# Half-tile handoff of the high and low adjacency parts between ScalarE, VectorE and TensorE in the two-operand pairs

A Trainium2 kernel in raw Bass, reviewed for correctness before it was run.

## The reference

~~~python
import numpy as np
import jax
import jax.numpy as jnp
def _softmax(x, axis=-1):
    return jax.nn.softmax(x, axis=axis)
def _gelu(x):
    return jax.nn.gelu(x, approximate=True)
def _silu(x):
    return jax.nn.silu(x)
def _sigmoid(x):
    return jax.nn.sigmoid(x)
def _layernorm(x, axis=-1, eps=1e-5):
    m = jnp.mean(x, axis=axis, keepdims=True)
    v = jnp.var(x, axis=axis, keepdims=True)
    return (x - m) / jnp.sqrt(v + eps)
def _scatter_add(tgt, idx, src, axis=0):
    return tgt.at[idx].add(src)
def _segment_sum(src, seg, n):
    return jax.ops.segment_sum(src, seg, n)
kernel_name = 'mk_adj_resnorm_d4_adj_64_e7ca5b'
def setup_inputs(seed: int = 0):
    np.random.seed(seed)
    _w = jnp.asarray
    def _rec_inputs():
        import jax
        import jax.numpy as jnp
        _gk = jax.random.key(seed)
        x = -0.000929 + 1 * jax.random.normal(jax.random.fold_in(_gk, 1), (8192, 64), jnp.float32)
        _a = jax.random.bernoulli(jax.random.fold_in(_gk, 2), 0.00195312, (8192, 8192))
        _a = jnp.logical_or(_a, jnp.eye(8192, dtype=bool))
        _af = _a.astype(jnp.float32)
        _af = _af * jax.random.uniform(jax.random.fold_in(_gk, 3), (8192, 8192), jnp.float32, 0.05, 1)
        adj = _af
        return x, adj
    x, adj = _rec_inputs()
    def _L0_gnn_setup():
        import jax, jax.numpy as jnp
        import numpy as np
        N, D, H = (16384, 64, 256)
        GAIN = 0.2
        key = jax.random.key(seed)
        ks = jax.random.split(key, 6)
        X = jax.random.normal(ks[0], (N, D), dtype=jnp.float32)
        t = jax.random.uniform(ks[1], (1,), dtype=jnp.float32)
        Wt = jax.random.uniform(ks[2], (N, N), dtype=jnp.float32)
        B = GAIN * jnp.eye(D, dtype=jnp.float32) + 0.01 * jax.random.normal(ks[3], (D, D), dtype=jnp.float32)
        W1 = jax.random.normal(ks[4], (D + 1, H), dtype=jnp.float32) * (1.0 / np.sqrt(D + 1))
        b1 = jnp.zeros((H,), dtype=jnp.float32)
        W2 = jax.random.normal(ks[5], (H, D), dtype=jnp.float32) * (1.0 / np.sqrt(H))
        b2 = jnp.zeros((D,), dtype=jnp.float32)
        return {'X': X, 't': t, 'Wt': Wt, 'B': B, 'W1': W1, 'b1': b1, 'W2': W2, 'b2': b2}
    _L0_gnn_all = _L0_gnn_setup()
    _L0_gnn_in = {k: v for k, v in _L0_gnn_all.items() if k in ('t', 'B', 'W1', 'b1', 'W2', 'b2', )}
    del _L0_gnn_all
    def _L1_gnn_setup():
        import jax, jax.numpy as jnp
        import numpy as np
        N, F_IN, F_OUT, K = (16384, 64, 64, 3)
        key = jax.random.key(seed)
        k1, k2, k3, k4 = jax.random.split(key, 4)
        x = jax.random.normal(k1, (N, F_IN), dtype=jnp.float32)
        L_tilde = jax.random.normal(k2, (N, N), dtype=jnp.float32) / np.float32(np.sqrt(N))
        stdv = 1.0 / np.sqrt(F_OUT)
        weights = jax.random.uniform(k3, (K + 1, F_IN, F_OUT), dtype=jnp.float32, minval=-stdv, maxval=stdv)
        bias = jax.random.uniform(k4, (F_OUT,), dtype=jnp.float32, minval=-stdv, maxval=stdv)
        return {'x': x, 'L_tilde': L_tilde, 'weights': weights, 'bias': bias}
    _L1_gnn_all = _L1_gnn_setup()
    _L1_gnn_in = {k: v for k, v in _L1_gnn_all.items() if k in ('weights', 'bias', )}
    del _L1_gnn_all
    def _L2_gnn_setup():
        import jax, jax.numpy as jnp
        import numpy as np
        N, D_IN, D_OUT = (16384, 64, 64)
        AVG_DEG = 32.0
        L2_EPS = 1e-12
        key = jax.random.key(seed)
        kx, ka, kw, kb = jax.random.split(key, 4)
        X = jax.random.normal(kx, (N, D_IN), dtype=jnp.float32)
        adj = (jax.random.uniform(ka, (N, N)) < AVG_DEG / N).astype(jnp.float32)
        bound = 1.0 / np.sqrt(2 * D_IN)
        W = jax.random.uniform(kw, (2 * D_IN, D_OUT), dtype=jnp.float32, minval=-bound, maxval=bound)
        b = jax.random.uniform(kb, (D_OUT,), dtype=jnp.float32, minval=-bound, maxval=bound)
        return {'X': X, 'adj': adj, 'W': W, 'b': b}
    _L2_gnn_all = _L2_gnn_setup()
    _L2_gnn_in = {k: v for k, v in _L2_gnn_all.items() if k in ('W', 'b', )}
    del _L2_gnn_all
    def _L3_gnn_setup():
        import jax, jax.numpy as jnp
        import numpy as np
        N, D_IN, D_OUT = (8192, 64, 64)
        MAX_NEIGH = 100
        DECAY = 0.5
        key = jax.random.key(seed)
        k1, k2, k3, k4 = jax.random.split(key, 4)
        stdv = 1.0 / np.sqrt(D_OUT)
        inputs = {'input': jax.random.normal(k1, (N, D_IN), dtype=jnp.float32), 'adj': jax.random.randint(k2, (N, N), 0, 2).astype(jnp.float32), 'weight': jax.random.uniform(k3, (D_IN, D_OUT), minval=-stdv, maxval=stdv, dtype=jnp.float32), 'bias': jax.random.uniform(k4, (D_OUT,), minval=-stdv, maxval=stdv, dtype=jnp.float32)}
        return inputs
    _L3_gnn_all = _L3_gnn_setup()
    _L3_gnn_in = {k: v for k, v in _L3_gnn_all.items() if k in ('weight', 'bias', )}
    del _L3_gnn_all
    return {
        "x": x,
        "adj": adj,
        "L0_gnn_t": _L0_gnn_in["t"],
        "L0_gnn_B": _L0_gnn_in["B"],
        "L0_gnn_W1": _L0_gnn_in["W1"],
        "L0_gnn_b1": _L0_gnn_in["b1"],
        "L0_gnn_W2": _L0_gnn_in["W2"],
        "L0_gnn_b2": _L0_gnn_in["b2"],
        "L1_gnn_weights": _L1_gnn_in["weights"],
        "L1_gnn_bias": _L1_gnn_in["bias"],
        "L2_gnn_W": _L2_gnn_in["W"],
        "L2_gnn_b": _L2_gnn_in["b"],
        "L3_gnn_weight": _L3_gnn_in["weight"],
        "L3_gnn_bias": _L3_gnn_in["bias"],
    }
def reference(x, adj, L0_gnn_t, L0_gnn_B, L0_gnn_W1, L0_gnn_b1, L0_gnn_W2, L0_gnn_b2, L1_gnn_weights, L1_gnn_bias, L2_gnn_W, L2_gnn_b, L3_gnn_weight, L3_gnn_bias):
    import jax
    import jax.numpy as jnp
    def _L0_gnn_ref(X, t, Wt, B, W1, b1, W2, b2):
        import jax, jax.numpy as jnp
        import numpy as np
        N, D, H = (16384, 64, 256)
        GAIN = 0.2
        n = X.shape[0]
        tcol = jnp.broadcast_to(t.reshape(1, 1), (n, 1))
        h = jnp.tanh(jnp.concatenate([X, tcol], axis=1) @ W1 + b1)
        u_intra = h @ W2 + b2
        XB = X @ B.T
        u_comm = Wt @ XB - jnp.sum(Wt, axis=1, keepdims=True) * XB
        return u_intra + u_comm
    def _L1_gnn_ref(x, L_tilde, weights, bias):
        import jax, jax.numpy as jnp
        import numpy as np
        N, F_IN, F_OUT, K = (16384, 64, 64, 3)
        T_prev = x
        out = T_prev @ weights[0]
        T_curr = L_tilde @ x
        out = out + T_curr @ weights[1]
        for k in range(2, K + 1):
            T_next = 2.0 * (L_tilde @ T_curr) - T_prev
            out = out + T_next @ weights[k]
            T_prev, T_curr = (T_curr, T_next)
        return out + bias
    def _L2_gnn_ref(X, adj, W, b):
        import jax, jax.numpy as jnp
        import numpy as np
        N, D_IN, D_OUT = (16384, 64, 64)
        AVG_DEG = 32.0
        L2_EPS = 1e-12
        deg = jnp.clip(jnp.sum(adj, axis=1, keepdims=True) + 1.0, 1.0, None)
        h_neigh = (adj @ X + X) / deg
        concat = jnp.concatenate([X, h_neigh], axis=1)
        z = concat @ W + b
        out = jax.nn.relu(z)
        norm = jnp.linalg.norm(out, axis=1, keepdims=True)
        return out / jnp.maximum(norm, L2_EPS)
    def _L3_gnn_ref(input, adj, weight, bias):
        import jax, jax.numpy as jnp
        import numpy as np
        N, D_IN, D_OUT = (8192, 64, 64)
        MAX_NEIGH = 100
        DECAY = 0.5
        support = input @ weight
        mask = (adj != 0).astype(support.dtype)
        rank = jnp.cumsum(mask, axis=1)
        deg = rank[:, -1:]
        k = jnp.minimum(deg, float(MAX_NEIGH))
        pos = rank - (deg - k)
        w = mask * jnp.where(pos > 0, DECAY ** (k - pos), 0.0)
        out = w @ support + bias
        return out
    x = _layernorm(x + _L0_gnn_ref(x, L0_gnn_t, adj, L0_gnn_B, L0_gnn_W1, L0_gnn_b1, L0_gnn_W2, L0_gnn_b2), axis=-1)
    x = _layernorm(x + _L1_gnn_ref(x, adj, L1_gnn_weights, L1_gnn_bias), axis=-1)
    x = _layernorm(x + _L2_gnn_ref(x, adj, L2_gnn_W, L2_gnn_b), axis=-1)
    x = _layernorm(x + _L3_gnn_ref(x, adj, L3_gnn_weight, L3_gnn_bias), axis=-1)
    return x
_drawn_inputs = setup_inputs
def setup_inputs(seed=0):
    import zlib
    import numpy as np
    out = dict(_drawn_inputs(seed))
    spreads = {'L0_gnn_b1': (0.0, 0.1), 'L0_gnn_b2': (0.0, 0.1)}
    factors = {'L1_gnn_bias': 64.0, 'L2_gnn_b': 5.873}
    for name, (base, spread) in spreads.items():
        noise = np.random.default_rng([zlib.crc32(name.encode()), seed]).standard_normal(out[name].shape)
        drawn = base * np.exp(spread * noise) if base else spread * noise
        out[name] = jnp.asarray(drawn.astype(out[name].dtype))
    for name, factor in factors.items():
        out[name] = (out[name] * factor).astype(out[name].dtype)
    return out
~~~

## The kernel before

This version passed the check below.

Parts that the change does not touch are left out, as marked.

~~~python
import math
from collections import namedtuple
import concourse.bass as bass
from concourse import mybir
from concourse.alu_op_type import AluOpType as ALU
Pair = namedtuple("Pair", "c k r kind I J pr opens closes first_of_block")
def block_of(k, r, NB):
    return NB - 1 - r if k % 2 else r
def sweep_groups(k, NB):
    blocks = [block_of(k, r, NB) for r in range(NB)]
    out = []
    if k == 1:
        for r in range(3):
            out += [("S", r, blocks[r:])] + ([("P", r, blocks[:r])] if r else [])
        order = ("P3 P3 S3 P3 S3 S3 P4 S3 S3 P4 P4 S4 P4 S4 P5 S4 P5 S4 P5 P5 S5 P5 S5 P6 P6 S5 "
                 "P6 P6 P6 P6 S6 P7 P7 P7 S6 P7 P7 P7 P7 S7")
        left = {f"P{r}": blocks[:r] for r in range(3, NB)} | {f"S{r}": blocks[r:] for r in range(3, NB)}
        for name in order.split():
            out.append((name[0], int(name[1:]), left[name][:1]))
            left[name] = left[name][1:]
        assert not any(left.values())
        return out
# ... lines 23 to 30 left out
def graph_layers(nc, at, x_cols, t_col, b_t, w1, w1_t, b1_c, w2, bias_rows, l1_w, l2_w, l3_w,
                 ident, rank_mats, pick, out):
    f32, f32r, bf16 = mybir.dt.float32, mybir.dt.float32r, mybir.dt.bfloat16
    ACT = mybir.ActivationFunctionType
    AX = mybir.AxisListType.X
    P = 128
    D = x_cols.shape[0]
    N = x_cols.shape[1]
    BLK = 1024
    NB = N // BLK
    G = N // P
    Q = BLK // P
    NP = 4
    NR = 7
    NH = 2
    NW = 4
    HALF = 512
    HID = w1.shape[1]
    HC = HID // P
    EPS = 1e-5
    L2_EPS = 1e-12
    CUT = 100
    MARK = 256
    LN2 = math.log(2.0)
    SCALE = float(2 ** (127 - CUT))
# ... lines 56 to 65 left out
    XF, _ = place("XF", [P, G, 2, 2, D], f32, T_at)
    SV, SV_at = place("SV", [P, N], f32)
    O, _ = place("O", [P, G, D], f32)
    raw, raw_at = place("raw", [P, NR, 2, BLK], f32)
    lo, _ = place("lo", [P, NR, 2, BLK], f32r, raw_at)
    hi, _ = place("hi", [P, NH, 2, BLK], f32r)
    UT, UT_at = place("UT", [P, BLK], f32)
    TT, _ = place("TT", [D, BLK], f32, UT_at)
    OT, _ = place("OT", [P, BLK], f32, UT_at)
    ST1, GS_at = place("ST1", [P, Q, 2, D], f32)
    ST = [place("ST0", [P, Q, 2, D], f32, UT_at)[0], ST1]
    TX, _ = place("TX", [D + 1, BLK], f32, GS_at)
# ... lines 78 to 97 left out
    XS, _ = place("XS", [P, BLK], f32r, GS_at)
# ... lines 99 to 103 left out
    RS, _ = place("RS", [P, G], f32)
    RD, _ = place("RD", [P, G], f32)
# ... lines 106 to 110 left out
    S, _ = place("S", [P, G, 2 * D], f32r, SV_at)
    block_bytes = Q * 4 * D * 4
    M, _ = place("M", [P, Q, BLK], bf16, T_at + 6 * block_bytes)
    Wf, _ = place("Wf", [P, NW, BLK], f32r, T_at + 4 * block_bytes)
    assert at_off[0] <= nc.sbuf_usable_end, (at_off, nc.sbuf_usable_end)
    sem = nc.alloc_semaphore
    raw_in = [sem(f"raw_in{s}") for s in range(NR)]
    hi_done, lo_done = sem("hi_done"), sem("lo_done")
    hi_used, pair_done = sem("hi_used"), sem("pair_done")
    sv_act, sv_dve = sem("sv_act"), sem("sv_dve")
    ut_act, ut_dve = sem("ut_act"), sem("ut_dve")
# ... lines 122 to 142 left out
    ACC = [nc.alloc_psum_tensor(f"ACC{a}", [P, BLK], f32) for a in range(2)]
    PSF = nc.alloc_psum_tensor("PSF", [P, Q, P], f32)
    PST = nc.alloc_psum_tensor("PST", [P, BLK], f32)[:]
# ... lines 146 to 158 left out
    for k in range(1, 6):
        for kind, r, blocks in sweep_groups(k, NB):
# ... lines 161 to 165 left out
            for J in blocks:
                for pr in range(NP):
                    pairs.append(Pair(len(pairs), k, r, kind, block_of(k, r, NB), J, pr,
                                      J == whole[0] and pr == 0, J == whole[-1] and pr == NP - 1, pr == 0))
# ... lines 170 to 350 left out
        if k == 1:
            if kind == "P":
                kept = [(sv_act, act_sv["keep", k, r])]
                return kept + [(ut_dve, dve_ut["ut", k, r]) if r < 3 else (ut_act, act_ut["ut", k, r])]
            if r < 3:
                return [(ut_act, act_ut["ut", k, r])]
            return [(ut_dve, dve_ut["ut", k, r]), (ut_act, act_ut["ut_lo", k, r])]
        if kind == "D":
            return [(sv_act, act_sv["diag", k, r])] + ([(sv_dve, dve_sv["diag", k, r])] if r < NB - 1 else [])
        return [(sv_dve, dve_sv["sum", k, r])] + ([(sv_act, act_sv["keep", k, r])] if k < 5 else [])
    held_before, holder = {}, {}
    for key in group_order:
        held_before[key] = holder.get(acc_of[key])
        holder[acc_of[key]] = key
    rank_banks = (ACC[1 - last_acc][:], ACC[last_acc][:])
    out_acc = (PST, PSF_flat)
    with nc.Block() as block:
        @block.sync
        def _(sp):
            for c in range(n_all):
                for b in range(NB):
                    if c == max(b * NP - 6, b):
                        part = cols(block_of(1, b, NB))
                        sp.dma_start(SV[0:D, part], x_cols[:, part]).then_inc(c_x[b], 16)
                if c < n_pairs:
                    I, J, pr = pairs[c].I, pairs[c].J, pairs[c].pr
                else:
                    I, o = divmod(c - n_pairs, NB * NP)
                    J, pr = divmod(NB * NP - 1 - o, NP)
                s, before = c % NR, c - NR
                if 0 <= before < n_pairs:
                    sp.wait_ge(pair_done, before + 1)
                elif before >= n_pairs:
                    sp.wait_ge(half[0], 2 * (before - n_pairs) + 2)
                    sp.wait_ge(half[1], 2 * (before - n_pairs) + 2)
                sp.dma_start(raw[:, s], at[(I * NB + J) * NP + pr].rearrange(
                    "p (s i) -> p s i", s=2)).then_inc(raw_in[s], 16)
        @block.gpsimd
        def _(pool):
            nc.gpsimd.memset(T[:, :, 0, 0, D - 1].bitcast(f32), 1.0).then_inc(pool_chain, 1)
            pool.wait_ge(pool_chain, 1)
            nc.gpsimd.memset(XF[:, :, 0, 1, D - 1], 1.0).then_inc(pool_chain, 1)
            pool.wait_ge(pool_chain, 2)
            nc.gpsimd.memset(T[:, :, 1, 0, D - 1].bitcast(f32), 0.0).then_inc(pool_ready, 1)
            for n, src in enumerate((w1_t, b1_c, t_col)):
                pool.dma_start(hb_sb[:, n, :], src).then_inc(c_hid, 16)
            for lo_p in (0, D):
                pool.dma_start(l1w_sb[lo_p:lo_p + D], l1_w).then_inc(c_rest, 16)
                pool.dma_start(w1_sb[lo_p:lo_p + D], w1).then_inc(c_w, 16)
            pool.dma_start(rank_f[:], rank_mats).then_inc(c_rest, 16)
            pool.dma_start(eye[:], ident).then_inc(c_rest, 16)
            pool.dma_start(pick1[:], pick).then_inc(c_rest, 16)
            pool.dma_start(w2_sb[:], w2).then_inc(c_w, 16)
            pool.wait_ge(h_done, 2 * NB)
            nc.gpsimd.memset(l2w_sb[D:D + 1, D:2 * D], 0.0).then_inc(pool_chain, 1)
            pool.wait_ge(pool_chain, 3)
            for lo_p in (0, D):
                pool.dma_start(l2wb[lo_p:lo_p + D], l2_w[:, D:2 * D]).then_inc(c_late, 16)
            for dst, src in ((l2w_sb[0:D], l2_w), (l3w_sb[:], l3_w), (l2w_sb[D:D + 1, 0:D], bias_rows[0:1, 2, :])):
                pool.dma_start(dst, src).then_inc(c_late, 16)
            for I in range(NB - 1):
                pool.wait_ge(out_ready, I + 1)
                pool.dma_start(out[I], O[:, gs(I), :]).then_inc(out_all, 16)
        @block.scalar
        def _(act):
            roots = [0]
            act.dma_start(cx[:], b_t).then_inc(c_cx, 16)
            act.dma_start(bias[:], bias_rows).then_inc(c_bias, 16)
            def high_part(b):
                act.wait_ge(xb_done, b + 1)
                nc.scalar.copy(T[:, gs(block_of(1, b, NB)), 0, 0, 0:D - 1], PSF[:, :, 0:D - 1]).then_inc(th_done, 1)
            def split_hi(c):
                n = split_no[c]
                act.wait_ge(raw_in[c % NR], 16 * (c // NR + 1))
                if n >= NH:
                    act.wait_ge(hi_used, n - NH + 1)
                    act.wait_ge(lo_done, n - NH + 1)
                nc.scalar.copy(hi[:, n % NH], raw[:, c % NR]).then_inc(hi_done, 1)
            def weights(m):
                act.wait_ge(rank_done, m + 1)
                if m >= NW:
                    act.wait_ge(weigh_done, m - NW + 1)
                nc.scalar.activation(Wf[:, m % NW, :], rank_banks[m % 2], ACT.Exp, scale=-LN2,
                                     bias=w_bias[:, 0:1]).then_inc(wt_done, 1)
            def root():
                roots[0] += 1
                act.wait_ge(var_ready, roots[0])
                nc.scalar.activation(st2[:], st1[:], ACT.Sqrt).then_inc(sd_ready, 1)
            def out_root(part):
                roots[0] += 1
                act.wait_ge(var_ready, roots[0])
                nc.scalar.activation(RD[:, part], RS[:, part], ACT.Sqrt).then_inc(sd_ready, 1)
            def evacuate_out(I):
                act.wait_ge(weigh_done, (I + 1) * G)
                nc.scalar.copy(OT[:], out_acc[I % 2]).then_inc(ot_done, 1)
            def step(what, k, r):
                I, u, v = block_of(k, r, NB), ph(u_slot(k)), ph(1 - u_slot(k))
                if what == "diag":
                    part = v if r < NB - 1 else slice(0, P)
                    act.wait_ge(pair_done, group_end[k, "D", r] + 1)
                    nc.scalar.copy(SV[part, cols(I)], ACC[acc_of[k, "D", r]][part, :]).then_inc(sv_act, 1)
                elif what == "ut":
                    kind, part = ("S", slice(0, P)) if r < 3 else ("P", ph(0))
                    act.wait_ge(pair_done, group_end[k, kind, r] + 1)
                    if r:
                        act.wait_ge(w_done, r)
                    nc.scalar.copy(UT[part], ACC[acc_of[k, kind, r]][part, :]).then_inc(ut_act, 1)
                elif what == "ut_lo":
                    act.wait_ge(pair_done, group_end[k, "S", r] + 1)
                    nc.scalar.copy(UT[ph(1)], ACC[acc_of[k, "S", r]][ph(1), :]).then_inc(ut_act, 1)
                elif what == "t_hi":
                    high_part(r)
                elif what == "x_hi":
                    if net_no[r]:
                        act.wait_ge(h_done, 2 * net_no[r])
                    act.wait_ge(c_x[r], 16)
                    nc.scalar.copy(XS[0:D], SV[0:D, cols(I)]).then_inc(xh_done, 1)
                elif what == "keep":
                    if k == 1:
                        act.wait_ge(pair_done, group_end[k, "P", r] + 1)
                    else:
                        act.wait_ge(comb_done, combs["comb", k, r])
                    nc.scalar.copy(SV[v, cols(I)], ACC[acc_of[k, "P", r]][v, :]).then_inc(sv_act, 1)
                elif what in ("tanh0", "tanh1"):
                    c = int(what[-1])
                    if c == 0:
                        act.wait_ge(const_ready, 1)
                        if under_way[r]:
                            act.wait_ge(res_done, under_way[r])
                        if sum(net_no[e] < net_no[r] for e in ahead):
                            act.wait_ge(intra_done, sum(net_no[e] < net_no[r] for e in ahead))
                    act.wait_ge(h_done, 2 * net_no[r] + c + 1)
                    nc.scalar.activation(hT[:, c, :], PST, ACT.Tanh, bias=hb_sb[:, 0, c:c + 1]).then_inc(
                        tanh_done, 1)
                elif what == "root":
                    root()
                elif what == "z_sq":
                    act.wait_ge(z_done, r + 1)
                    nc.scalar.activation(sq[:], xr[:], ACT.Square).then_inc(sq_done, 1)
                elif what == "v_hi":
                    act.wait_ge(x_done, r + 1)
                    nc.scalar.copy(T[:, gs(I), 0, v_of(k)], xr[:]).then_inc(vh_done, 1)
                elif what == "tt":
                    act.wait_ge(tp_done, tps["tp", k, r])
                    src = PSF_flat if (k, r) == (5, NB - 1) else PST
                    nc.scalar.copy(TT[:], src[0:D, :]).then_inc(tt_done, 1)
                elif what == "tx":
                    act.wait_ge(tpx_done, r + 1)
                    nc.scalar.copy(TX[0:D, :], PST[0:D, :]).then_inc(tx_done, 1)
                elif what == "s_hi":
                    act.wait_ge(w_done, NB + r + 1)
                    nc.scalar.activation(S[:, gs(I), 0:D], PSF[:, :, 0:D], ACT.Copy, scale=SCALE).then_inc(
# ... lines 503 to 511 left out
                elif what == "keep_x":
                    act.wait_ge(x_done, tps["tp", k, r])
                    nc.scalar.copy(O[:, gs(I), :], xr[:]).then_inc(keep_done, 1)
                elif what == "ot":
                    evacuate_out(r)
# ... lines 517 to 520 left out
                    out_root(slice(0, r * Q))
            high_part(0)
            for c in range(n_all):
                if c < n_pairs:
                    if c in split_no:
                        split_hi(c)
                else:
                    weights(2 * (c - n_pairs))
                    weights(2 * (c - n_pairs) + 1)
                for args in steps("ACT", c):
                    step(*args)
            evacuate_out(NB - 1)
            nc.scalar.activation(spare[:], w_bias[:], ACT.Sqrt, scale=0.0)
            out_root(slice((NB - 1) * Q, G))
            act.wait_ge(out_ready, NB)
            act.dma_start(out[NB - 1], O[:, gs(NB - 1), :]).then_inc(out_last, 16)
            act.wait_ge(out_last, 16)
            act.wait_ge(out_all, 16 * (NB - 1))
        @block.vector
        def _(dve):
            links, roots = [0], [0]
            tt, ts = nc.vector.tensor_tensor, nc.vector.tensor_scalar
            stt, copy = nc.vector.scalar_tensor_tensor, nc.vector.tensor_copy
            a0, a1 = ph(0), ph(1)
            def link(ins):
                links[0] += 1
                ins.then_inc(dve_chain, 1)
                dve.wait_ge(dve_chain, links[0])
            def over_feats(col):
                return col.unsqueeze(2).broadcast_to([P, Q, D])
            def over_rows(row):
                return row.unsqueeze(1).broadcast_to([P, Q, D])
            def operand_parts(b):
                g, most = gs(block_of(1, b, NB)), slice(0, D - 1)
                dve.wait_ge(th_done, b + 1)
                copy(XF[:, g, 0, 1, most], PSF[:, :, most]).then_inc(t_init, 1)
                tt(T[:, g, 1, 0, most], PSF[:, :, most], T[:, g, 0, 0, most].bitcast(f32), ALU.subtract).then_inc(
                    t_low, 1)
            def x_itself(b):
                g = gs(block_of(1, b, NB))
                copy(RD[:, g], PSF[:, :, D - 1])
                if b == 0:
                    dve.wait_ge(c_bias, 16)
                    link(nc.vector.tensor_reduce(st1[:, 0:4], bias[:], AX, ALU.add))
                    link(stt(bias[:], st1[:, 0:4].unsqueeze(2).broadcast_to([P, 4, D]), -1.0 / D, bias[:],
                             ALU.mult, ALU.add))
                tt(O[:, g], PSF[:, :, D:2 * D], over_rows(bias[:, 0, :]), ALU.add).then_inc(psf_free, 1)
            def consts():
                dve.wait_ge(c_hid, 48)
                dve.wait_ge(c_rest, 16 * 5)
                dve.wait_ge(c_w, 48)
                nc.vector.tensor_reduce(st1[:, 0:4], l1w_sb[:], AX, ALU.add)
                link(nc.vector.tensor_reduce(st3[:, 0:HC], w2_sb[:], AX, ALU.add))
                stt(w2_sb[:], st3[:, 0:HC].unsqueeze(2).broadcast_to([P, HC, D]), -1.0 / D, w2_sb[:],
                    ALU.mult, ALU.add)
                link(stt(l1w_sb[:], st1[:, 0:4].unsqueeze(2).broadcast_to([P, 4, D]), -1.0 / D, l1w_sb[:],
                         ALU.mult, ALU.add))
                link(copy(w1_hi[:], w1_sb[:]))
                tt(w1_lo[:], w1_sb[:], w1_hi[:].bitcast(f32), ALU.subtract)
                link(tt(hb_sb[:, 0, :], hb_sb[:, 0, :], hb_sb[:, 2, :], ALU.mult))
                tt(hb_sb[:, 0, :], hb_sb[:, 0, :], hb_sb[:, 1, :], ALU.add)
                copy(rank_b[:], rank_f[:])
                tt(w02[:], l1w_sb[a0, 0, :], l1w_sb[a0, 2, :], ALU.subtract)
                copy(both[a0, :], eye[a0, 0:D])
                copy(both[a1, :], eye[a1, D:2 * D])
                for a, one in ((a0, eye[a0, 0:D]), (a1, eye[a1, D:2 * D])):
                    copy(comb2[a, 0:D], one)
                    ts(comb3[a, 0:D], one, 2.0, None, ALU.mult)
                tt(comb2[:, D:2 * D], l1w_sb[:, 1, :], l1w_sb[:, 3, :], ALU.subtract)
                ts(comb3[:, D:2 * D], l1w_sb[:, 2, :], 2.0, None, ALU.mult)
                nc.vector.memset(w_bias[:], -LN2 * (127 - CUT + MARK))
                ts(comb4[:], l1w_sb[:, 3, :], 2.0, None, ALU.mult).then_inc(const_ready, 1)
            def split_lo(c):
                n = split_no[c]
                dve.wait_ge(hi_done, n + 1)
                tt(lo[:, c % NR], raw[:, c % NR], hi[:, n % NH].bitcast(f32), ALU.subtract).then_inc(lo_done, 1)
            def count(m):
                c = n_pairs + m // 2
                if m % 2 == 0:
                    dve.wait_ge(raw_in[c % NR], 16 * (c // NR + 1))
                if m >= Q - 1:
                    dve.wait_ge(rank_done, m - Q + 2)
                for h in range(2):
                    part = slice(h * HALF, (h + 1) * HALF)
                    src = raw[:, c % NR, 1 - m % 2, part]
                    if m % G == 0:
                        ins = ts(M[:, (m + 1) % Q, part], src, 0.0, None, ALU.not_equal)
                    else:
                        dve.wait_ge(half[h], m)
                        ins = stt(M[:, (m + 1) % Q, part], src, 0.0, M[:, m % Q, part], ALU.not_equal, ALU.add)
                    ins.then_inc(half[h], 1)
            def row_sums():
                link(nc.vector.tensor_reduce(st1[:], xr[:], AX, ALU.add))
            def less_means():
                row_sums()
                return stt(xr[:], over_feats(st1[:]), -1.0 / D, xr[:], ALU.mult, ALU.add)
            def variance():
                link(tt(sq[:], xr[:], xr[:], ALU.mult))
                mean_squares()
            def mean_squares():
                link(nc.vector.tensor_reduce(st1[:], sq[:], AX, ALU.add))
                ts(st1[:], st1[:], 1.0 / D, EPS, ALU.mult, ALU.add).then_inc(var_ready, 1)
            def rooted():
                roots[0] += 1
                dve.wait_ge(sd_ready, roots[0])
            def scale(dst):
                rooted()
                link(nc.vector.reciprocal(st3[:], st2[:]))
                return tt(dst, xr[:], over_feats(st3[:]), ALU.mult)
            def write_v(k, I, src):
                dst = T[:, gs(I), :, 1 - u_slot(k)]
                link(copy(dst[:, :, 0], src))
                return tt(dst[:, :, 1], src, dst[:, :, 0].bitcast(f32), ALU.subtract)
            def fin_a(k, r, I):
                g, f0, f1 = gs(I), PSF[:, :, 0:D], PSF[:, :, D:2 * D]
                dve.wait_ge(comb_done, combs["comb", k, r])
                if k == 1:
                    copy(RS[:, g], PSF[:, :, D])
                    link(tt(sq[:], sq[:], over_feats(PSF[:, :, D]), ALU.mult))
                    tt(xr[:], f0, sq[:], ALU.subtract).then_inc(psf_free, 1)
                    dve.wait_ge(psf_free, psf_put["comb", k, r])
                elif k == 2:
                    write_v(k, I, f0).then_inc(v_done, 1)
                    tt(O[:, g, :], O[:, g, :], f1, ALU.add).then_inc(psf_free, 1)
                elif k == 3:
                    link(tt(xr[:], f0, xo[:], ALU.subtract))
                    write_v(k, I, xr[:]).then_inc(v_done, 1)
                    tt(O[:, g, :], O[:, g, :], f1, ALU.add).then_inc(psf_free, 1)
                elif k == 4:
                    tt(xr[:], f0, O[:, g, :], ALU.add).then_inc(psf_free, 1)
                    dve.wait_ge(psf_free, psf_put["comb", k, r])
                    variance()
                else:
                    link(tt(sq[:], f1, over_feats(RD[:, g]), ALU.mult))
                    if r:
                        dve.wait_ge(tp_done, tps["tp", k, r - 1])
                        dve.wait_ge(keep_done, r)
                    tt(xr[:], f0, sq[:], ALU.add).then_inc(psf_free, 1)
            def fin_b(k, I):
                if k == 1:
                    scale(xr[:]).then_inc(x_done, 1)
                else:
                    link(scale(O[:, gs(I), :]))
                    write_v(k, I, O[:, gs(I), :]).then_inc(v_done, 1)
            def step(what, k, r):
                I, u = block_of(k, r, NB), ph(u_slot(k))
                g = gs(I)
                if what == "consts":
                    consts()
                elif what == "t_init":
                    operand_parts(r)
                    x_itself(r)
                elif what == "x_lo":
                    dve.wait_ge(xh_done, net_no[r] + 1)
                    tt(XS[D:2 * D], SV[0:D, cols(I)], XS[0:D].bitcast(f32), ALU.subtract).then_inc(xs_done, 1)
                elif what == "intra":
                    dve.wait_ge(intra_done, [e for e in net_order if e in ahead].index(r) + 1)
# ... lines 678 to 716 left out
                elif what == "xb_sum":
                    dve.wait_ge(comb_done, combs["comb", k, r])
                    copy(sq[:, :, D - 1], RD[:, g])
                    tt(sq[:, :, 0:D - 1], T[:, g, 0, 0, 0:D - 1].bitcast(f32), T[:, g, 1, 0, 0:D - 1].bitcast(f32),
                       ALU.add).then_inc(xb_sum_done, 1)
# ... lines 722 to 727 left out
                elif what == "v_lo":
                    dve.wait_ge(vh_done, r + 1)
                    tt(T[:, g, 1, v_of(k)], xr[:], T[:, g, 0, v_of(k)].bitcast(f32), ALU.subtract).then_inc(v_done, 1)
                elif what == "fin_a":
                    fin_a(k, r, I)
# ... lines 733 to 757 left out
                elif what == "s_lo":
                    dve.wait_ge(shi_done, r + 1)
                    stt(S[:, g, D:2 * D], PSF[:, :, 0:D], SCALE, S[:, g, 0:D].bitcast(f32), ALU.mult,
                        ALU.subtract).then_inc(s_done, 1)
                    dve.wait_ge(s_done, r + 1)
                    dve.sem_inc(psf_free, 1)
# ... lines 764 to 787 left out
                link(nc.vector.tensor_reduce(RS[:, gs(I)], sq[:], AX, ALU.add))
            def out_var(part):
                ts(RS[:, part], RS[:, part], 1.0 / D, EPS, ALU.mult, ALU.add).then_inc(var_ready, 1)
            def out_scale(I):
                tt(O[:, gs(I), :], O[:, gs(I), :], over_feats(RD[:, gs(I)]), ALU.mult).then_inc(out_ready, 1)
            dve.wait_ge(c_cx, 16)
            link(nc.vector.tensor_reduce(st1[0:D, 0:1], cx[:, 0:D], AX, ALU.add))
            stt(cx[:, 0:D], st1[0:D, 0:1].broadcast_to([D, D]), -1.0 / D, cx[:, 0:D], ALU.mult, ALU.add).then_inc(
                cx_ready, 1)
            operand_parts(0)
            x_itself(0)
            for c in range(n_all):
                if c < n_pairs:
                    if c in split_no:
                        split_lo(c)
                else:
                    count(2 * (c - n_pairs))
                    count(2 * (c - n_pairs) + 1)
                for args in steps("DVE", c):
                    step(*args)
            out_a(NB - 1)
            dve.wait_ge(rows_used, NB)
            link(tt(sq[:], O[:, gs(NB - 1), :], O[:, gs(NB - 1), :], ALU.mult))
            out_d(NB - 1)
            out_var(gs(NB - 1))
            rooted()
            link(nc.vector.reciprocal(RD[:, gs(NB - 1)], RD[:, gs(NB - 1)]))
            out_scale(NB - 1)
        @block.tensor
        def _(pe):
            mm = nc.tensor.matmul
            def open_acc(key):
                before = held_before[key]
                if before is not None:
                    for counter, n in readers(*before):
                        pe.wait_ge(counter, n)
            def operand_there(p):
                if p.k == 1:
                    if p.r == 0:
                        pe.wait_ge(t_init, p.c // NP + 1)
                        pe.wait_ge(pool_ready, 1)
                    elif p.kind == "P":
                        pe.wait_ge(v_done, v_count[1, p.J])
                        pe.wait_ge(t_low, p.J + 1)
                elif p.kind == "D" or p.k == 5:
                    pe.wait_ge(st_done, dve_st["st", p.k, block_of(p.k, p.J, NB)])
                else:
                    pe.wait_ge(v_done, v_count[p.k, p.J])
            def multiply(p):
                if p.first_of_block:
                    operand_there(p)
                if p.opens:
                    open_acc((p.k, p.kind, p.r))
                if two_operands(p):
                    multiply_two(p)
                else:
                    multiply_one(p)
            def multiply_one(p):
                k = p.k
                acc = ACC[acc_of[k, p.kind, p.r]]
                pe.wait_ge(raw_in[p.c % NR], 16 * (p.c // NR + 1))
                for h in range(2):
                    part = slice(h * HALF, (h + 1) * HALF)
                    for s in range(2):
                        if k == 3:
                            w = ST[d_turn[k, p.r] % 2][:, 2 * p.pr + s, 0]
                        else:
                            w = XF[:, p.J * Q + 2 * p.pr + s, 0, v_of(k)]
                        ins = mm(acc[ph(s), part], w, raw[:, p.c % NR, s, part], start=p.opens, stop=p.closes)
                ins.then_inc(pair_done, 1)
            def multiply_two(p):
                acc, n = ACC[acc_of[p.k, p.kind, p.r]], split_no[p.c]
                g = p.J * Q + 2 * p.pr
                ws = [[T[:, g + s, t].rearrange("p t d -> p (t d)") for t in range(2)] for s in range(2)]
                pe.wait_ge(hi_done, n + 1)
                for s in range(2):
                    for i, w in enumerate(ws[s]):
                        for h in range(2):
                            part = slice(h * HALF, (h + 1) * HALF)
                            ins = mm(acc[:, part], w, hi[:, n % NH, s, part],
                                     start=p.opens and s == 0 and i == 0, stop=False)
                ins.then_inc(hi_used, 1)
                pe.wait_ge(lo_done, n + 1)
                for s in range(2):
                    for h in range(2):
                        part = slice(h * HALF, (h + 1) * HALF)
                        ins = mm(acc[:, part], ws[s][0], lo[:, p.c % NR, s, part], start=False, stop=p.closes and s == 1)
                ins.then_inc(pair_done, 1)
            def centred_x(b):
                I = block_of(1, b, NB)
                pe.wait_ge(cx_ready, 1)
                pe.wait_ge(c_x[b], 16)
                if b:
                    pe.wait_ge(psf_free, psf_put["xb", 0, b] - 1)
                for q in range(Q):
                    last = mm(PSF[:, q, :], SV[0:D, I * BLK + q * P:I * BLK + (q + 1) * P], cx[:], start=True, stop=True)
                last.then_inc(xb_done, 1)
            def transpose(dst, src):
                for q in range(Q):
                    last = nc.tensor.transpose(dst[0:D, q * P:(q + 1) * P], src[:, q, :], eye[:])
                return last
            def pst_free(what, r):
                for (name, k, row), n in pst_turn.items():
                    if n == pst_turn[what, 5, r] - 1:
                        if name == "tp":
                            pe.wait_ge(tt_done, tps[name, k, row])
                        else:
                            pe.wait_ge(tx_done, row + 1)
            def step(what, k, r):
                I = block_of(k, r, NB)
                qs = [slice(I * BLK + q * P, I * BLK + (q + 1) * P) for q in range(Q)]
                if what in ("hid0", "hid1"):
                    c = int(what[-1])
                    if c == 0:
                        pe.wait_ge(const_ready, 1)
                        pe.wait_ge(xs_done, net_no[r] + 1)
                        if under_way[r]:
                            pe.wait_ge(tt_done, under_way[r])
                        if net_no[r]:
                            pe.wait_ge(tanh_done, 2 * net_no[r])
                    else:
                        pe.wait_ge(tanh_done, 2 * net_no[r] + 1)
                    for i, w in enumerate((w1_hi, w1_lo)):
                        for h in range(2):
                            part = slice(h * HALF, (h + 1) * HALF)
                            last = mm(PST[:, part], w[:, c * P:(c + 1) * P], XS[:, part], start=i == 0, stop=i == 1)
                    last.then_inc(h_done, 1)
                elif what == "xb":
                    centred_x(r)
                elif what == "intra":
                    pe.wait_ge(tanh_done, 2 * net_no[r] + 2)
                    pe.wait_ge(psf_free, psf_put["intra", k, r] - 1)
                    for q in range(Q):
                        for c in range(HC):
                            last = mm(PSF[:, q, 0:D], hT[:, c, q * P:(q + 1) * P], w2_sb[:, c, :], start=c == 0,
                                      stop=c == HC - 1)
                    last.then_inc(intra_done, 1)
                elif what == "comb":
                    if k == 1:
                        if r not in ahead:
                            pe.wait_ge(tanh_done, 2 * net_no[r] + 2)
                        if r == 0 or r >= 3:
                            pe.wait_ge(ut_act, act_ut["ut_lo" if r else "ut", k, r])
                        if r:
                            pe.wait_ge(ut_dve, dve_ut["ut", k, r])
                    else:
                        pe.wait_ge(sv_act, act_sv["diag", k, r])
                        pe.wait_ge(sv_dve, dve_sv["sum" if r else "diag", k, r])
                    if k == 5:
                        pe.wait_ge(tx_done, r + 1)
                    if psf_put["comb", k, r] > 1:
                        pe.wait_ge(psf_free, psf_put["comb", k, r] - 1)
                    for q in range(Q):
                        if k == 1:
                            part = slice(q * P, (q + 1) * P)
                            last = mm(PSF[:, q, 0:D + 1], UT[:, part], pick1[:], start=True, stop=r in ahead)
                            for c in () if r in ahead else range(HC):
                                last = mm(PSF[:, q, 0:D], hT[:, c, part], w2_sb[:, c, :], start=False,
                                          stop=c == HC - 1)
# ... lines 947 to 978 left out
            def rank(m):
# ... lines 980 to 986 left out
                for i, (mat, slot, h) in enumerate(terms):
                    part = slice(h * HALF, (h + 1) * HALF)
                    ins = mm(rank_banks[m % 2][:, part], rank_b[:, mat, :], M[:, slot, part], start=i < 2,
                             stop=i >= len(terms) - 2)
                ins.then_inc(rank_done, 1)
            def weigh(m):
                I, o = divmod(m, G)
# ... lines 994 to 999 left out
                for h in range(2):
                    part = slice(h * HALF, (h + 1) * HALF)
                    ins = mm(out_acc[I % 2][:, part], S[:, g, :], Wf[:, m % NW, part], start=o == 0, stop=o == G - 1)
                ins.then_inc(weigh_done, 1)
            def rows_out(I):
                pe.wait_ge(ot_done, I + 1)
# ... lines 1006 to 1029 left out
_INS = ["at", "x_cols", "t_col", "b_t", "w1", "w1_t", "b1_c", "w2", "bias_rows", "l1_w", "l2_w",
        "l3_w", "ident", "rank_mats", "pick"]
def lay_out(x, adj, L0_gnn_t, L0_gnn_B, L0_gnn_W1, L0_gnn_b1, L0_gnn_W2, L0_gnn_b2, L1_gnn_weights,
            L1_gnn_bias, L2_gnn_W, L2_gnn_b, L3_gnn_weight, L3_gnn_bias):
    import numpy as np
    P, BLK = 128, 1024
    c = np.ascontiguousarray
    x, adj = np.asarray(x), np.asarray(adj)
    N, D = x.shape
    NB, Q = N // BLK, BLK // P
    w1 = np.asarray(L0_gnn_W1)
    HID = w1.shape[1]
# ... lines 1042 to 1065 left out
def build(nc, arrays, N, D):
    args = [nc.dram_tensor(f"in_{n}", arrays[n].shape, mybir.dt.float32, kind="ExternalInput").ap() for n in _INS]
    out = nc.dram_tensor("out_0", (N // 1024, 128, 8, D), mybir.dt.float32, kind="ExternalOutput").ap()
    graph_layers(nc, *args, out)
def kernel(**inputs):
# ... lines 1071 to 1074 left out
    N, D = inputs["x"].shape
# ... lines 1076 to 1080 left out
~~~

## The change

For the pairs that multiply with split operands, each [128, 2, 1024] adjacency tile is rounded to a high part by ScalarE. VectorE then forms the remainder in place as the low part, and TensorE multiplies both. The change hands the tile over one 1024-column half at a time instead of whole. Each engine can therefore start on half 0 while the previous engine is still on half 1. `hi_done`, `lo_done` and `hi_used` now count two per split pair, and the matmul order is unchanged.

~~~diff
--- before.py
+++ after.py
@@ -421,12 +421,13 @@
                 nc.scalar.copy(T[:, gs(block_of(1, b, NB)), 0, 0, 0:D - 1], PSF[:, :, 0:D - 1]).then_inc(th_done, 1)
             def split_hi(c):
                 n = split_no[c]
                 act.wait_ge(raw_in[c % NR], 16 * (c // NR + 1))
-                if n >= NH:
-                    act.wait_ge(hi_used, n - NH + 1)
-                    act.wait_ge(lo_done, n - NH + 1)
-                nc.scalar.copy(hi[:, n % NH], raw[:, c % NR]).then_inc(hi_done, 1)
+                for s in range(2):
+                    if n >= NH:
+                        act.wait_ge(hi_used, 2 * (n - NH) + s + 1)
+                        act.wait_ge(lo_done, 2 * (n - NH) + s + 1)
+                    nc.scalar.copy(hi[:, n % NH, s], raw[:, c % NR, s]).then_inc(hi_done, 1)
             def weights(m):
                 act.wait_ge(rank_done, m + 1)
                 if m >= NW:
                     act.wait_ge(weigh_done, m - NW + 1)
@@ -591,10 +592,12 @@
                 nc.vector.memset(w_bias[:], -LN2 * (127 - CUT + MARK))
                 ts(comb4[:], l1w_sb[:, 3, :], 2.0, None, ALU.mult).then_inc(const_ready, 1)
             def split_lo(c):
                 n = split_no[c]
-                dve.wait_ge(hi_done, n + 1)
-                tt(lo[:, c % NR], raw[:, c % NR], hi[:, n % NH].bitcast(f32), ALU.subtract).then_inc(lo_done, 1)
+                for s in range(2):
+                    dve.wait_ge(hi_done, 2 * n + s + 1)
+                    tt(lo[:, c % NR, s], raw[:, c % NR, s], hi[:, n % NH, s].bitcast(f32), ALU.subtract).then_inc(
+                        lo_done, 1)
             def count(m):
                 c = n_pairs + m // 2
                 if m % 2 == 0:
                     dve.wait_ge(raw_in[c % NR], 16 * (c // NR + 1))
@@ -858,18 +861,18 @@
             def multiply_two(p):
                 acc, n = ACC[acc_of[p.k, p.kind, p.r]], split_no[p.c]
                 g = p.J * Q + 2 * p.pr
                 ws = [[T[:, g + s, t].rearrange("p t d -> p (t d)") for t in range(2)] for s in range(2)]
-                pe.wait_ge(hi_done, n + 1)
                 for s in range(2):
+                    pe.wait_ge(hi_done, 2 * n + s + 1)
                     for i, w in enumerate(ws[s]):
                         for h in range(2):
                             part = slice(h * HALF, (h + 1) * HALF)
                             ins = mm(acc[:, part], w, hi[:, n % NH, s, part],
                                      start=p.opens and s == 0 and i == 0, stop=False)
-                ins.then_inc(hi_used, 1)
-                pe.wait_ge(lo_done, n + 1)
+                    ins.then_inc(hi_used, 1)
                 for s in range(2):
+                    pe.wait_ge(lo_done, 2 * n + s + 1)
                     for h in range(2):
                         part = slice(h * HALF, (h + 1) * HALF)
                         ins = mm(acc[:, part], ws[s][0], lo[:, p.c % NR, s, part], start=False, stop=p.closes and s == 1)
                 ins.then_inc(pair_done, 1)
~~~

## The check

The check is the build for the chip, then a run in the instruction-level simulator with its race detector on. The run must end, and the outputs must be finite and agree with the reference within bounds. The ways it can end:

A. it passes
B. a data race: two accesses to the same memory (SBUF, PSUM or DRAM) that nothing orders, a PSUM bank conflict among them
C. a semaphore race: a wait that different increments can meet, or an increment or clear that is not ordered with a wait and can change what the wait sees
D. deadlock or hang: instructions wait on each other for ever, whether the build finds the cycle, the simulator stops, or the run times out
E. NaN or inf turns up in an output or on the way
F. wrong values: finite, but they differ from the reference by more than the check allows
G. a read of memory that was never written or still holds another tile's data, or an access out of bounds
H. the build refuses the kernel: no space, an operand or instruction that the hardware rules do not allow, or a check of the builder such as low-precision accumulation
I. the chip stops the program with an error

## The review, before the run

**Semaphore counts.** With n the split index and s the half, the three counters should each read 2n+s+1 after half s of split n.
- `hi_done`: ScalarE increments once per half copy. VectorE and TensorE both wait for `2 * n + s + 1`. This matches.
- `lo_done`: VectorE increments once per half subtract. TensorE waits for `2 * n + s + 1`, and ScalarE waits for `2 * (n - NH) + s + 1`. This matches.
- `hi_used`: `ins.then_inc(hi_used, 1)` now sits inside the first s loop, on the last matmul of that half, so it gives two per pair. ScalarE waits for `2 * (n - NH) + s + 1`. At n = 2 the waits are 1 and 2, exactly the two halves of split 0.

Each counter has a single incrementing engine working in program order, so no wait can be met by a foreign increment. There are at most 5·64·4 = 1280 pairs, so no counter passes 2560. `raw_in` already reaches 2496 over 1088 loads in 7 slots.

**`hi[:, n % NH, s]`.** ScalarE writes it; VectorE and TensorE read it. Reuse two splits later waits on both readers for the same half. Half 0 may be rewritten while TensorE still reads half 1 of split n-2, but the bytes are disjoint.

**`raw` and `lo`, which share one address.** This place deserves the least trust, because the low part overwrites its own source. VectorE writes `lo[:, c % NR, 0]` while ScalarE may still be reading `raw[:, c % NR, 1]`. Both tensors are [P, NR, 2, BLK] at 4 bytes per element, so half 0 covers bytes 0–4095 of the slot and half 1 covers 4096–8191. They do not overlap. Within one half, the ScalarE read precedes the VectorE write through `hi_done`. The subtract reads and writes identical positions, as before.

**DMA reuse of the slot.** SP waits for `pair_done` of pair c-NR. Before that increment TensorE has waited on both halves of `hi_done` and `lo_done`. ScalarE's reads, VectorE's read and write and TensorE's reads are therefore all behind it. DMA arrival reaches VectorE through ScalarE's `raw_in` wait, which covers the whole tile before half 0.

**Indirect orderings.** After a full pair, each engine has observed the same events as before: 2n+2 replaces n+1, and 2(n-NH)+2 replaces n-NH+1. Only ordering part-way through a pair is looser, that between its half 0 and half 1 of split n-2 included. The first matmuls no longer wait for ScalarE's second half copy, which they do not read. `open_acc` and `operand_there` still run before any matmul of the pair, so the accumulator and the T weights keep their own waits.

**Deadlock.** Each old instruction becomes two in the same engine order, and every wait asks for the same event or an earlier one. No new edge appears, so no cycle can form that was absent before.

**PSUM.** The matmul sequence and flags are unchanged: `start` only at s == 0, i == 0, and `stop` only on the last low half. The two h halves of ACC are 512 fp32 columns each, one bank each. The Trainium skill's PSUM page says a first matmul clears the bits of the whole bank it writes, on the 32-partition quadrants it touches. Here that still happens once per bank, on the first write of the group. Evacuation is still gated on `pair_done`.

**Completion signals.** Each increment is attached to the producing copy, subtract or matmul. The skill's TensorE page says matmuls finish in program order, so one increment on the last matmul of a half covers that half.

**Shapes and dtypes.** Operands go from [P, 2, 1024] to [P, 1024], contiguous, starting at partition 0, with the same f32 and f32r types. Each half of `hi` and `lo` is fully written before any read of that half.

**Numerics.** The operation is the same elementwise rounding and subtraction, with the same accumulation order. Results should be identical.

**Residual doubt.** A wait on one of the three counters in the parts left out, still in per-pair units, would be met too early. The visible waits are all converted, and `hi` discards its placement address, so aliasing onto it is unlikely.

Chances: A 0.91, B 0.03, C 0.015, D 0.02, E 0.003, F 0.007, G 0.005, H 0.008, I 0.002.

Forecast: A.

## The result

The version passed the check. It also gave the right result on a Trainium2 chip.

## Which parts matter

Each of these was run through the same check:

- the change without its part at lines 425 to 428 (from `if n >= NH:`) of the kernel before: failed with a data race ("RaceCondition: Single-core race (core 0) / WRITE(hi_55) without proper synchronization with prior op READ(hi_55) which is DVE instruction #81, but this WRITE is only synchronized with DVE instructions through #80. / Prior Instruction I-6525 : DVE TensorTensor wait:S[hi_done]>=2 out=[dt.float32r@lo_54_set+9216:[[14336, 128], [1, 1024]]] in=[dt.float32@raw_53_set+9216:[[14336, 128], [1, 1024]], dt.float32@hi_55_set+1024:[[4096, 128], [1, 1024]]] op=AluOpType.subtract  update:S[lo_done]++1")
- the change without its part at lines 595 to 596 (from `dve.wait_ge(hi_done, n + 1)`) of the kernel before: failed with a data race ("RaceCondition: Single-core race (core 0) / READ(hi_55) without proper synchronization with prior op WRITE(hi_55) which is Activation instruction #31, but this READ is only synchronized with Activation instructions through #30. / Prior Instruction I-2641 : ACT TensorCopy out=[dt.float32r@hi_55_set+1024:[[4096, 128], [1, 1024]]] in=[dt.float32@raw_53_set+9216:[[14336, 128], [1, 1024]]]  update:S[hi_done]++1")
- the change without its part at lines 869 to 872 (from `ins.then_inc(hi_used, 1)`) of the kernel before: failed with a data race ("RaceCondition: Single-core race (core 0) / READ(lo_54) without proper synchronization with prior op WRITE(lo_54) which is DVE instruction #81, but this READ is only synchronized with DVE instructions through #80. / Prior Instruction I-7865 : DVE TensorTensor wait:S[hi_done]>=2 out=[dt.float32r@lo_54_set+9216:[[14336, 128], [1, 1024]]] in=[dt.float32@raw_53_set+9216:[[14336, 128], [1, 1024]], dt.float32@hi_55_set+1024:[[4096, 128], [1, 1024]]] op=AluOpType.subtract  update:S[lo_done]++1")

## Why

The change holds because every increment and every wait on the three counters in the code shown moved from one per split pair to one per half. With n from `split_no` and s the half, `hi_done`, `lo_done` and `hi_used` each stand at 2n+s+1 after half s. Each counter has one incrementing engine working in program order. Three runs with one part left out mixed the two units, and each failed with a data race.

**Reuse of `hi`.** ScalarE rewrites slot `n % NH` two splits later. `act.wait_ge(lo_done, 2 * (n - NH) + s + 1)` orders it after VectorE's read of the same half, and the `hi_used` wait does so for TensorE's matmuls.

With the old `split_hi` kept, split 2 waits for `lo_done` at 2 - 2 + 1 = 1, which split 0's half 0 already meets. The tool names the unordered read: `wait:S[hi_done]>=2` gives 2·0+1+1, so n = 0, s = 1. The offset `hi_55_set+1024` is slot 0, half 1. The tool does not print the write itself. The first code that rewrites slot 0 is the copy of split 2.

**VectorE's read of `hi`.** `dve.wait_ge(hi_done, 2 * n + s + 1)` comes before each half subtract. With the old `split_lo` kept, `hi_done >= 1` is met after half 0 of split 0, yet the subtract reads the whole tile. The reported write goes to `hi_55_set+1024`, again slot 0, half 1. The reader is not printed. In the code shown, VectorE's wait is the only `hi_done` wait in old units in that run.

**TensorE's read of `lo`.** `pe.wait_ge(lo_done, 2 * n + s + 1)` precedes the low matmuls of half s. With the old lines kept, `n + 1` = 1 is met by half 0 of split 0. The named write is half 1 of split 0, at `lo_54_set+9216` = 4·2048 + 1024, slot 4. That run also kept one `hi_used` increment per pair. The tool reported the `lo` race first, so the run says nothing about `hi_used` alone.

**`lo` over `raw`.** The two share an address and a shape. VectorE's write to half 0 may overlap ScalarE's read of half 1, but these are elements 0–1023 and 1024–2047 of the slot. Within a half, `hi_done` puts ScalarE's read before VectorE's write. No run removes this order separately.

**Refill of `raw`.** SP still waits on `pair_done`, which is attached to the last low matmul. Before it, TensorE has waited for both halves of `lo_done`, and VectorE for both halves of `hi_done`.

**Waiting cycles.** Each new wait asks for the event the old one asked for, or for an earlier half of it, and each engine keeps its order. The passing run ended.

**Numbers.** The elementwise operations, the matmul order and the `start` and `stop` flags are unchanged. In `multiply_two` the differences are in the waits and increments: their positions, their number and the values waited for.

**Not settled.** TensorE's converted `hi_done` wait was not reverted alone (not run). By the count, the old wait would let split 0's half 1 matmuls start after half 0's copy, and at split 1 its value of 2 is already met by split 0's two copies. The `hi_used` move alone was not run either. No timing is shown, so whether the overlap saves time is open.

## On a chip

A simulator pass alone leaves open whether the real engines complete in the order the counters assume; here the version also gave the right result on a Trainium2 chip. The single `hi_used` increment on the last matmul of a half rests on the Trainium skill's TensorE page, which says matmuls start and finish in program order. Nothing shown gives the speed on the chip.

## The review in hindsight

The forecast was right. The deciding step was the first one: "the three counters should each read 2n+s+1 after half s of split n", checked against every visible increment and wait, with real values for `hi_used` at n = 2. The three runs with a part left out broke exactly that agreement, and all three ended as races.

The closing doubt, that a wait "still in per-pair units, would be met too early", describes the mechanism those runs showed.

The runs do not settle the review's ranking. The review gave least trust to `raw` and `lo` sharing an address. Its byte count there was correct, and no run isolates that place. The reports name `hi` twice and `lo` once, and each time the missing order traces to a wait left in the old unit. The agreement of units across the three engines is what the runs broke, and it received no worked example of a wrong value.

## What to carry to other kernels

When a handoff between engines is cut into smaller pieces, every increment and every wait on a counter that now counts the pieces must change unit together. Put the first trips into each formula: here a wait left at `n + 1` or `n - NH + 1` could be met after half 0 of split 0, with nothing ordering the write or read of the other half. Check the reuse wait of the producer as well as the waits of the consumers, since leaving either in the old unit gave a data race.
